# A change to a kernel

A Trainium2 kernel in raw Bass. Each change is traced through the code before it is run; then its result is given, and at the end why.

## The inputs

From the reference program:

~~~python
kernel_name = 'mk_hybrid_d1_jaxref_r8_883c7c'
~~~

The reference program's inputs, by name, type and shape:

~~~text
L0_attn_a_x: float32 [1, 2048, 128]
L0_attn_a_Wq: float32 [128, 128]
L0_attn_a_Wk: float32 [128, 128]
L0_attn_a_Wv: float32 [128, 128]
L0_attn_a_Wo: float32 [128, 128]
L0_attn_a_delta: float32 [128]
L0_attn_a_G1: float32 [128, 64]
L0_attn_a_G2: float32 [64, 128]
L0_attn_a_norm_w: float32 [128]
L0_attn_b_W_q: float32 [128, 128]
L0_attn_b_W_k: float32 [128, 128]
L0_attn_b_W_v: float32 [128, 128]
L0_attn_b_W_b: float32 [128, 4]
L0_attn_b_conv_w_q: float32 [128, 4]
L0_attn_b_conv_w_k: float32 [128, 4]
L0_attn_b_conv_w_v: float32 [128, 4]
L0_attn_b_fir_short_w: float32 [4, 32, 3]
L0_attn_b_fir_long_w: float32 [4, 32, 31]
L0_attn_b_W_fuse1: float32 [512, 256]
L0_attn_b_b_fuse1: float32 [256]
L0_attn_b_W_fuse2: float32 [256, 16]
L0_attn_b_b_fuse2: float32 [16]
L0_attn_b_others_log_tau: float32 [4]
L0_attn_b_norm_w: float32 [32]
L0_attn_b_W_o: float32 [128, 128]
L0_ffn_Wr: float32 [128, 16]
L0_ffn_br: float32 [16]
L0_ffn_W1: float32 [16, 128, 256]
L0_ffn_b1: float32 [16, 256]
L0_ffn_W2: float32 [16, 256, 128]
L0_ffn_b2: float32 [16, 128]
~~~

## The kernel

This version passes the check below. Parts that the changes do not touch are left out, as marked.

~~~python
from contextlib import ExitStack
import concourse.bass as bass
from concourse import mybir
ALU = mybir.AluOpType
ACT = mybir.ActivationFunctionType
AX = mybir.AxisListType.X
F32 = mybir.dt.float32
BF16 = mybir.dt.bfloat16
I32 = mybir.dt.int32
U32 = mybir.dt.uint32
P = 128
NT = 4
N = NT * P
CH = 32
NC = N // CH
LN_EPS = 1e-5
MAX_DECAY = 20.0
Z_MIN = -40.0
EXP_MIN = -80.0
def hybrid_kernel(nc, x, wq, wk, wv, wo, delta, g1, g2, norm_w, bwq, bwk, bwv, bwb, cwq, cwk, cwv, fir_s, fir_l,
                  wf1, bf1, wf2, bf2, log_tau, bnorm_w, bwo, wr, br, w1, b1, w2, b2, out):
    T = x.shape[1]
    NB = T // N
    E, _, HID = w1.shape
    HH = HID // P
    AH, AD = 2, 64
    BH, BD = 4, 32
    CAT = 3 * P
    TAPS = cwq.shape[1]
    HALO = TAPS - 1
    FS, FL = fir_s.shape[2], fir_l.shape[2]
    VHALO = FL - 1
    ctx = ExitStack()
    with ctx:
        def sb(name, shape, dt=F32):
            return ctx.enter_context(nc.sbuf_tensor(name, shape, dt))
        def sem(name):
            return ctx.enter_context(nc.semaphore(name))
        turn_sems = []
        def tsem(*names):
            made = [sem(n) for n in names]
            turn_sems.extend(made)
            return made
        bank = [ctx.enter_context(nc.psum_tensor(f"bank{i}", [P, 512], F32)) for i in range(8)]
        FH, FY = bank[0:2], bank[2]
        M0, M1, M2, M3 = M = bank[3:7]
        STATE = bank[7]
        X = sb("X", [P, T // P, P])
        Wq, Wk, Wv, Wo = (sb(n, [P, P]) for n in ("Wq", "Wk", "Wv", "Wo"))
        G1 = sb("G1", [P, AD])
        G2 = sb("G2", [AD, P])
        bWo, bWb = sb("bWo", [P, P]), sb("bWb", [P, BH])
        Wraw = sb("Wraw", [P, 3, P])
        WrawT = sb("WrawT", [P, 3, P])
        Wtap = sb("Wtap", [P, 3, P])
        WC = sb("WC", [P, TAPS, CAT])
        cw = sb("cw", [P, 3, TAPS])
        firs, firl = sb("firs", [P, FS]), sb("firl", [P, FL])
        Wf1 = sb("Wf1", [P, 4, HID])
        Wf2 = sb("Wf2", [P, HH, 4 * BH])
        bf1c = sb("bf1c", [P, HH])
        W1h, W1l = sb("W1h", [P, E, HID], BF16), sb("W1l", [P, E, HID], BF16)
        W2 = sb("W2", [P, E, HH, P])
        Wr = sb("Wr", [P, E])
        b1rows = sb("b1rows", [E * HH, P])
        b1c = sb("b1c", [P, E * HH])
        b2r = sb("b2r", [E, P])
        brow, bf2row = sb("brow", [1, E]), sb("bf2row", [1, 4 * BH])
        deltac, normc, bnormc = sb("deltac", [P, 1]), sb("normc", [P, 1]), sb("bnormc", [P, 1])
# ... lines 70 to 84 left out
            def __init__(self, s):
                self.st, self.mv = sb(f"st_{s}", [P, NT, 6]), sb(f"mv_{s}", [P, NT, 2])
                self.var, self.rstd = sb(f"var_{s}", [P, NT]), sb(f"rstd_{s}", [P, NT])
                self.xn = sb(f"xn_{s}", [P, NT, P])
                self.var_ready, self.rstd_ready, self.xn_ready = tsem(f"{s}_var", f"{s}_rstd", f"{s}_xn")
# ... lines 90 to 93 left out
        used = [0]
        def cut(shape):
            n = 1
            for d in shape[1:]:
                n *= d
            v = scratch[:, used[0]:used[0] + n]
            used[0] += n
            names = "abc"[:len(shape) - 1]
            if len(names) > 1:
                v = v.rearrange(f"p ({' '.join(names)}) -> p {' '.join(names)}",
                                **{k: d for k, d in zip(names[1:], shape[2:])})
            return v
        z, ez, zl, thq = (cut([P, N]) for _ in range(4))
        qs, ks, lnf, H = (cut([P, N]) for _ in range(4))
        D8, D16, D32, DT = (cut([P, N]) for _ in range(4))
        E8q, E8k, E16, E32, Ei, Et = (cut([P, N]) for _ in range(6))
        q8, k8, qk16, qk32, qi, ki = (cut([P, N]) for _ in range(6))
        Fd = sb("Fd", [P, NC])
        g1T = sb("g1T", [AD, N])
        sg = cut([P, NT, P])
        va = cut([P, NT, P])
        kt = cut([P, NT, P])
        KV = cut([P, 4, NT, AD])
        AT = sb("AT", [P, AH, NT, P])
        SA = sb("SA", [P, NC + 1, AD])
        og, osq = sb("og", [P, NT, P]), sb("osq", [P, NT, P])
        ss, ssr = sb("ss", [P, 32]), sb("ssr", [P, 32])
        oT = sb("oT", [P, N])
        xh, xl = sb("xh", [P, N], BF16), sb("xl", [P, N], BF16)
        acc = sb("acc", [P, NT, P])
        lg = sb("lg", [P, NT, E])
        top = sb("top", [P, NT, 8])
        topi = sb("topi", [P, NT, 8], U32)
        topf = sb("topf", [P, NT, 8])
        gap, th, wa, wb = (sb(n, [P, NT]) for n in ("gap", "th", "wa", "wb"))
        comb, comb2 = sb("comb", [P, NT, E]), sb("comb2", [P, NT, E])
        cT = sb("cT", [E, N])
        h = sb("h", [P, 2, HH, N])
        used[0] = 0
        QB = CAT + BH
        thB = cut([P, NT, QB])
        s2 = cut([P, NT, CAT])
        s2q = cut([P, NT, 2 * P])
        qn, kn, kb, vB = (cut([P, NT, P]) for _ in range(4))
        beta = cut([P, NT, BH])
        VK = cut([P, NT, BH, 2 * BD])
# ... lines 140 to 142 left out
        BA = cut([P, BH, NT, P])
        LT = cut([P, BH, NT, P])
        assert NT * (QB + CAT) >= (BH + 2) * N
        mark, used[0] = used[0], 0
        Tb = cut([P, BH, NT, P])
        Yb = cut([P, 2, NT, P])
        used[0] = mark
        fsT, flT = cut([P, NT, P]), cut([P, NT, P])
        TT = sb("TT", [P, BH, NT, P])
        EH = E // 2
# ... lines 153 to 163 left out
        t3, pr, pv, ls, lsm = (cut(s) for s in ([P, NT, BH], [P, NT, BH], [P, NT, BH], [P, NT, BH, 3], [P, NT, BH]))
        pe_, rs_, cc = cut([P, NT, BH, 3]), cut([P, NT, BH]), cut([P, NT, BH])
        pc = cut([P, NT, BH, 3])
        m1_, m2_, m3_, m4_ = (BA[:, i, :, :] for i in range(4))
        assert used[0] <= scratch.shape[1]
        l_x, l_a, l_b, l_small, l_w1, l_w2 = (sem(n) for n in ("l_x", "l_a", "l_b", "l_small", "l_w1", "l_w2"))
        const_steps, consts, w1_high, w1_split = (sem(n) for n in ("const_steps", "consts", "w1_high", "w1_split"))
        s_rawT, s_rawTs, s_tap, s_tapT, s_tapS, s_b1T, s_itau = (
            sem(n) for n in ("s_rawT", "s_rawTs", "s_tap", "s_tapT", "s_tapS", "s_b1T", "s_itau"))
        zeroed, s_state0 = sem("zeroed"), sem("s_state0")
        stored, arrive, go = sem("stored"), sem("arrive"), (sem("go_even"), sem("go_odd"))
        vstep, mixer_done, moe_done, rms_var, rms_r = tsem("vector_steps", "mixer_done", "moe_done", "rms_var", "rms_r")
        f_xT, f_xTs, f_xl, f_lg, f_gap, f_th, f_comb, f_cT, f_cTs, f_b2, f_b2s, f_up, f_h, f_dn, f_acc = tsem(
            "f_xT", "f_xTs", "f_xl", "f_lg", "f_gap", "f_th", "f_comb", "f_cT", "f_cTs", "f_b2", "f_b2s", "f_up", "f_h",
            "f_dn", "f_acc")
        m_xT, = tsem("m_xT")
        a_proj, a_gate, a_g1s, a_vs, a_z, a_th, a_e, a_lnf, a_zl, a_k, a_q = tsem(
            "a_proj", "a_gate", "a_g1s", "a_vs", "a_z", "a_th", "a_e", "a_lnf", "a_zl", "a_k", "a_q")
        a_H, a_DT, a_D8, a_D16, a_D32, a_exps, a_q8, a_qk, a_ki = tsem(
            "a_H", "a_DT", "a_D8", "a_D16", "a_D32", "a_exps", "a_q8", "a_qk", "a_ki")
        a_sc, a_AT, a_kiT, a_kts, a_KV, a_KVs, a_S, a_o, a_og, a_osq, a_on, a_oT, a_oTs, a_out = tsem(
# ... lines 185 to 202 left out
        def flat(t):
            return t[:, :, :].rearrange("p t d -> p (t d)")
        def tile(t, i):
            return t[:, i * P:(i + 1) * P]
        def heads(t):
            return t[:, :, :].rearrange("p t (h d) -> p (t h) d", d=BD)
        def spread(ap, n):
            return ap.unsqueeze(2).broadcast_to([P, ap.shape[1], n])
        x_dram = x[0].rearrange("(t p) d -> p t d", p=P)
        out_dram = out[0].rearrange("(t p) d -> p t d", p=P)
        MOE_STEPS = 5 + 4 * E + 2
        INV = 4 * BH + 2
        FIR_AT = 6
        GLA_PACE = [1, 1, 6, 5, 5, 5, 5, 5, 5, 4, 5, 4, 5, 4]
        DELTA_PACE = [2, 2, 3, 2, 3] + [1] * 4 + [1] * INV + [1, 1] + [1, 0] * NC + [2, 2, 2, 2, 2, 1, 1, 1, 1, 1]
        def turn(moe, mixer, pace, norm, late=False):
            left = MOE_STEPS if moe else 0
            def moe_steps(count):
                nonlocal left
                for _ in range(min(count, left)):
                    next(moe)
                    left -= 1
# ... lines 225 to 236 left out
        def turn_over(eng, parity):
            eng.drain().then_inc(arrive, 1)
            eng.wait_ge(go[parity], 1)
            eng.drain()
        def all_turns(eng, moe, gla, delta, norm):
            turn(None, None, [], norm(0))
            turn_over(eng, 0)
            turn(None, gla(0, True), GLA_PACE, norm(1))
            turn_over(eng, 1)
            turn(moe(0), gla(1), GLA_PACE, norm(0, True), late=True)
            turn_over(eng, 0)
            with eng.Fori(0, NB - 2) as i:
                turn(moe(i + 1), delta(i), DELTA_PACE, norm(i + 2))
                turn_over(eng, 1)
                turn(moe(i), gla(i + 2), GLA_PACE, norm(i + 1))
                turn_over(eng, 0)
            turn(moe(NB - 1), delta(NB - 2), DELTA_PACE, norm(NB - 1, True), late=True)
            turn_over(eng, 1)
            turn(moe(NB - 2), delta(NB - 1), DELTA_PACE, None)
            turn_over(eng, 0)
            turn(moe(NB - 1), None, [], None)
            eng.drain().then_inc(arrive, 1)
        block = ctx.enter_context(nc.Block())
        @block.sync
        def _(sp):
            sp.dma_start(X[:, :, :], x_dram).then_inc(l_x, 16)
            for t, src in ((Wq, wq), (Wk, wk), (Wv, wv), (Wo, wo), (G1, g1), (G2, g2)):
                sp.dma_start(t[:, :], src).then_inc(l_a, 16)
            col = "(p a) -> p a"
            sp.dma_start(deltac[:, :], delta.rearrange(col, a=1)).then_inc(l_a, 16)
            sp.dma_start(normc[:, :], norm_w.rearrange(col, a=1)).then_inc(l_a, 16)
            for i, (w, c) in enumerate(((bwq, cwq), (bwk, cwk), (bwv, cwv))):
                sp.dma_start(Wraw[:, i, :], w).then_inc(l_b, 16)
                sp.dma_start(cw[:, i, :], c).then_inc(l_b, 16)
            sp.dma_start(Wr[:, :], wr).then_inc(l_small, 16)
            sp.dma_start(brow[:, :], br.rearrange("(a n) -> a n", a=1)).then_inc(l_small, 16)
            sp.dma_start(b1rows[:, :], b1.rearrange("e (m h) -> (e m) h", h=P)).then_inc(l_small, 16)
            sp.dma_start(b2r[:, :], b2).then_inc(l_small, 16)
            sp.dma_start(bWb[:, :], bwb).then_inc(l_small, 16)
            sp.dma_start(bWo[:, :], bwo).then_inc(l_small, 16)
            sp.dma_start(firs[:, :], fir_s.rearrange("h d k -> (h d) k")).then_inc(l_small, 16)
            sp.dma_start(firl[:, :], fir_l.rearrange("h d k -> (h d) k")).then_inc(l_small, 16)
            sp.dma_start(Wf1[:, :, :], wf1.rearrange("(k p) n -> p k n", p=P)).then_inc(l_small, 16)
            sp.dma_start(Wf2[:, :, :], wf2.rearrange("(k p) n -> p k n", p=P)).then_inc(l_small, 16)
            for m in range(HH):
                sp.dma_start(bf1c[:, m:m + 1], bf1[m * P:(m + 1) * P].rearrange(col, a=1)).then_inc(l_small, 16)
            sp.dma_start(bf2row[:, :], bf2.rearrange("(a n) -> a n", a=1)).then_inc(l_small, 16)
            for i in range(BH):
                sp.dma_start(bnormc[i * BD:(i + 1) * BD, :], bnorm_w.rearrange(col, a=1)).then_inc(l_small, 16)
            sp.dma_start(itau[:, :], log_tau.rearrange("(a n) -> a n", a=1).broadcast_to([P, BH])).then_inc(l_small, 16)
            for i in range(2):
                sp.dma_start(W1f[i], w1[i * EH:(i + 1) * EH].rearrange("e d h -> d e h")).then_inc(l_w1, 16)
            def clear(parity):
                sp.wait_ge(arrive, 4)
                for first, count in turn_ranges:
                    sp.sem_clear(range(first, first + count))
                sp.sem_clear(arrive)
                sp.sem_clear(go[1 - parity])
                sp.sem_inc(go[parity], 1)
            def store(b):
                sp.wait_ge(moe_done, 1)
                sp.dma_start(out_dram[:, bass.ds(b * NT, NT), :], X[:, bass.ds(b * NT, NT), :]).then_inc(stored, 16)
            for parity in (0, 1, 0):
                clear(parity)
            with sp.Fori(0, NB - 2) as i:
                clear(1)
                store(i)
                clear(0)
            clear(1)
            store(NB - 2)
            clear(0)
            store(NB - 1)
            sp.wait_ge(stored, 16 * NB)
        N_SMALL = 10 + HH + 1 + BH + 1
        @block.gpsimd
        def _(pool):
            steps = [0]
            def done(ins):
                steps[0] += 1
                ins.then_inc(const_steps, 1)
                pool.wait_ge(const_steps, steps[0])
            def keep(t, pattern, base, cm, fill=0.0, op=ALU.is_ge):
                done(pool.affine_select(out=t, in_=t, compare_op=op, fill=fill, base=base, pattern=pattern,
                                        channel_multiplier=cm))
# ... lines 321 to 324 left out
            done(pool.memset(ones[:, :], 1.0))
            pool.nop().then_inc(consts, 1)
            done(pool.iota(iota_e[:, :].bitcast(I32), pattern=[[1, E]], base=0, channel_multiplier=0))
            done(pool.tensor_copy(iota_e[:, :], iota_e[:, :].bitcast(I32)))
# ... lines 329 to 333 left out
            for m, w in ((m16, 16), (m32, 32)):
# ... lines 335 to 337 left out
                keep(m[:, :, :], [[0, NT], [w, k], [0, w // 2]], w // 2 - 1, -1)
            pool.nop().then_inc(consts, 1)
            def delta_constants():
                for m, v, s in ((upneg, -1.0, -1), (upinc, 1.0, 0)):
                    done(pool.memset(m[:, :, :], v))
                    keep(m[:, :, :], [[0, NT], [1, P]], s, -1)
                    keep(m[:, :, :], [[0, NT], [-CH, P // CH], [0, CH]], 0, 1)
                done(pool.memset(same[:, :], 1.0))
                keep(same[:, :], [[-CH, P // CH], [0, CH]], 0, 1)
                keep(same[:, :], [[CH, P // CH], [0, CH]], CH - 1, -1)
                done(pool.memset(lev[:, :, :], 0.0))
                done(pool.memset(lev0[:, :], 0.0))
                for l in range(4):
                    w = 4 << l
                    left = lev[:, l, :].rearrange("p (k i) -> p k i", i=w)[:, :, 0:w // 2]
                    done(pool.memset(left, 1.0))
                    keep(left, [[-w, P // w], [0, w // 2]], -(w // 2), 1)
                    keep(left, [[w, P // w], [0, w // 2]], w - 1, -1)
                right = lev0[:, :].rearrange("p (k i) -> p k i", i=2)[:, :, 1:2]
                done(pool.memset(right, 1.0))
                keep(right, [[-2, P // 2], [0, 1]], 0, 1)
                keep(right, [[2, P // 2], [0, 1]], 0, -1)
                pool.nop().then_inc(consts, 1)
            def w1_small():
                for i in range(2):
                    pool.wait_ge(w1_high, i + 1)
                    pool.tensor_tensor(W1l[:, i * EH:(i + 1) * EH, :], W1f[i], W1h[:, i * EH:(i + 1) * EH, :],
                                       ALU.subtract).then_inc(w1_split, 1)
            def power(out_, in_, n, waits, done_sem, value=1):
                pool.wait_ge(waits, value)
                pool.tensor_tensor(out_, in_, mhalf[:, 0:n], ALU.pow).then_inc(done_sem, 1)
            def rstd(m):
                power(m.rstd[:, :], m.var[:, :], NT, m.var_ready, m.rstd_ready)
            def norm(b, late=False):
                rstd(mn)
                yield
                yield
            def moe(b):
                rstd(fn)
                for _ in range(MOE_STEPS):
                    yield
            def gla(b, first=False):
                if first:
                    delta_constants()
                for _ in range(len(GLA_PACE) - 1):
                    yield
                pool.wait_ge(a_k, 1)
                pool.wait_ge(a_q, 1)
                pool.wait_ge(a_exps, 2)
                pool.tensor_tensor(ki[:, :], ks[:, :], Et[:, :], ALU.mult).then_inc(a_ki, 1)
                pool.tensor_tensor(qi[:, :], qs[:, :], Ei[:, :], ALU.mult).then_inc(a_ki, 1)
                if first:
                    w1_small()
                power(ssr[:, 0:8], ss[:, 0:8], 8, rms_var, rms_r)
                yield
            def delta(b):
                for _ in range(len(DELTA_PACE) - 1):
                    yield
                pool.tensor_copy(TT[:, :, :, :].rearrange("p h t i -> p (h t) i"),
                                 ident[:, :].unsqueeze(1).broadcast_to([P, BH * NT, P])).then_inc(b_ident, 1)
                power(ssr[:, 0:32], ss[:, 0:32], 32, b_ss, b_rn)
                pool.wait_ge(b_trs, 1)
                taps = [("odd", flB, firl, FL, i) for i in range(1, FL, 2)]
                for i in range(FS):
                    taps.insert(2 * i, ("short", fs, firs, FS, i))
                begun = []
                for k, (name, dst, w, n, i) in enumerate(taps):
                    src = vT[:, VHALO - (n - 1) + i:VHALO - (n - 1) + i + N]
                    if k > 1:
                        pool.wait_ge(pstep, 2 * k - 2)
                    if name in begun:
                        pool.tensor_scalar(tap[:, k % 2, :], src, w[:, i:i + 1], None, ALU.mult).then_inc(pstep, 1)
                        pool.wait_ge(pstep, 2 * k + 1)
                        pool.tensor_tensor(dst, dst, tap[:, k % 2, :], ALU.add).then_inc(pstep, 1)
                    else:
                        pool.tensor_scalar(dst, src, w[:, i:i + 1], None, ALU.mult).then_inc(pstep, 2)
                        begun.append(name)
                pool.wait_ge(pstep, 2 * len(taps))
                pool.drain().then_inc(b_fs, 1)
                power(ssr[:, 0:16], ss[:, 0:16], 16, rms_var, rms_r)
                yield
            all_turns(pool, moe, gla, delta, norm)
        @block.scalar
        def _(act):
            for e0 in range(0, E, 4):
                act.dma_start(W2[:, e0:e0 + 4, :, :].rearrange("p e m n -> p (e m) n"),
                              w2[e0:e0 + 4].rearrange("e (m p) n -> p (e m) n", p=P)).then_inc(l_w2, 16)
            act.wait_ge(l_small, 16 * N_SMALL)
            act.activation(itau[:, :], itau[:, :], ACT.Exp, scale=-1.0).then_inc(s_itau, 1)
            act.wait_ge(s_rawT, 1)
            act.copy(WrawT[:, :, :].rearrange("p i d -> p (i d)"), M1[:, 0:3 * P]).then_inc(s_rawTs, 1)
            act.wait_ge(s_b1T, 1)
            act.copy(b1c[:, :], M3[:, 0:E * HH]).then_inc(s_rawTs, 1)
            for i in range(TAPS):
                act.wait_ge(s_tapT, i + 1)
                act.copy(WC[:, i, :], M2[:, 0:CAT]).then_inc(s_tapS, 1)
            def w1_large():
                act.wait_ge(l_w1, 32)
                for i in range(2):
                    act.copy(W1h[:, i * EH:(i + 1) * EH, :], W1f[i]).then_inc(w1_high, 1)
            def moe(b):
                yield
                act.wait_ge(f_xT, 1)
                act.copy(xTf[:, :], FH[0][:, :]).then_inc(f_xTs, 1)
                act.copy(xh[:, :], FH[0][:, :]).then_inc(f_xTs, 1)
                yield
                yield
                yield
                act.wait_ge(f_gap, 1)
                act.activation(th[:, :], gap[:, :], ACT.Tanh, scale=0.5).then_inc(f_th, 1)
                yield
                for e in range(E + 1):
                    if e < E:
                        for m in range(HH):
                            act.wait_ge(f_up, HH * e + m + 1)
                            if e >= 2 and m == 0:
                                act.wait_ge(f_dn, e - 1)
                            act.activation(h[:, e % 2, m, :], FH[m][:, :], ACT.Gelu,
                                           bias=b1c[:, e * HH + m:e * HH + m + 1]).then_inc(f_h, 1)
                            yield
                    if e == 1:
                        act.wait_ge(f_cT, 1)
                        act.copy(cT[:, :], FY[0:E, :]).then_inc(f_cTs, 1)
                        yield
                    if e:
                        yield
                        yield
                yield
            def norm(b, late=False):
                yield
                act.wait_ge(m_xT, 1)
                act.copy(xT[:, HALO:HALO + N], M0[:, :])
                yield
            def gla(b, first=False):
                act.wait_ge(a_proj, 1)
                act.activation(thq[:, :], M1[:, :], ACT.Tanh, scale=0.5).then_inc(a_th, 1)
                act.wait_ge(a_proj, 3)
                act.copy(flat(va), M3[:, :]).then_inc(a_vs, 1)
                act.wait_ge(a_proj, 4)
                act.copy(g1T[:, :], M0[0:AD, :]).then_inc(a_g1s, 1)
                yield
                act.wait_ge(a_gate, 1)
                act.activation(flat(sg), M3[:, :], ACT.Tanh, scale=0.5).then_inc(a_th, 1)
                yield
                act.preload_act_table_set("natural_log_exp_and_others")
                act.wait_ge(a_z, 1)
                act.activation(ez[:, :], z[:, :], ACT.Exp, scale=-1.0).then_inc(a_e, 1)
                act.wait_ge(a_e, 1)
                act.activation(lnf[:, :], ez[:, :], ACT.Ln, bias=1.0).then_inc(a_lnf, 1)
                act.wait_ge(a_zl, 1)
                act.activation(ks[:, :], zl[:, :], ACT.Exp, scale=-1.0).then_inc(a_k, 1)
                act.wait_ge(a_H, 1)
                act.activation(Ei[:, :], H[:, :], ACT.Exp, scale=-1.0).then_inc(a_exps, 1)
                act.wait_ge(a_DT, 1)
                act.activation(Et[:, :], DT[:, :], ACT.Exp, scale=-1.0).then_inc(a_exps, 1)
                act.activation(Fd[:, :], H[:, CH - 1:N:CH], ACT.Exp, scale=-1.0).then_inc(a_exps, 1)
                act.wait_ge(a_D8, 1)
                act.activation(E8q[:, :], D8[:, :], ACT.Exp, scale=-1.0).then_inc(a_exps, 1)
                act.activation(E8k[:, :], D8[:, :], ACT.Exp).then_inc(a_exps, 1)
                act.wait_ge(a_D16, 2)
                act.activation(E16[:, :], D16[:, :], ACT.Exp, scale=-1.0).then_inc(a_exps, 1)
                act.wait_ge(a_D32, 2)
                act.activation(E32[:, :], D32[:, :], ACT.Exp, scale=-1.0).then_inc(a_exps, 1)
                if first:
                    w1_large()
                yield
                yield
                yield
                yield
                act.wait_ge(a_kiT, 1)
                act.copy(flat(kt), M1[:, :]).then_inc(a_kts, 1)
                yield
                for c, bk in enumerate((M0, M2, M3, M1)):
                    act.wait_ge(a_KV, c + 1)
                    act.copy(KV[:, c, :, :].rearrange("p t d -> p (t d)"), bk[:, 0:NT * AD]).then_inc(a_KVs, 1)
                yield
                yield
                yield
                yield
                act.wait_ge(a_og, 1)
                act.activation(flat(osq), flat(og), ACT.Square).then_inc(a_osq, 1)
                yield
                act.wait_ge(a_oT, 1)
                act.activation(oT[:, :], M1[:, :], ACT.Copy, scale=normc[:, :]).then_inc(a_oTs, 1)
                yield
                yield
            def delta(b):
                for t in range(NT):
                    act.wait_ge(b_conv, t + 1)
                    act.activation(thB[:, t, :], M[(t + 1) % 4][:, 0:QB], ACT.Tanh, scale=0.5).then_inc(b_th, 1)
                    if t % 2:
                        yield
                act.copy(xT[:, 0:HALO], xT[:, N:N + HALO]).then_inc(b_halo, 1)
                act.wait_ge(b_s2, NT)
                act.activation(s2q[:, :, :], s2[:, :, 0:2 * P], ACT.Square).then_inc(b_sq, 1)
                act.activation(vB[:, :, :], s2[:, :, 2 * P:CAT], ACT.Copy, scale=0.5).then_inc(b_v, 1)
                yield
                act.wait_ge(b_tr, 1)
                act.copy(vT[:, VHALO:VHALO + N], M1[:, :]).then_inc(b_trs, 1)
                yield
                for i, (dst, bk) in enumerate(((knT, M2), (kbT, M3), (qT, M0))):
                    act.wait_ge(b_tr, i + 2)
                    act.copy(dst, bk[:, :]).then_inc(b_trs, 1)
                yield
                for _ in range(4):
                    yield
                for u in range(INV):
                    if u < INV - 2:
                        act.wait_ge(b_Y, u + 1)
                        if u > 1:
                            act.wait_ge(b_Z, u - 1)
                        act.copy(flat(Yb[:, u % 2, :, :]), (M1, M3)[u % 2][:, :]).then_inc(b_Ys, 1)
                    yield
                for i, bk in enumerate((M3, M0)):
                    act.wait_ge(b_UW, i + 1)
                    uw = bk[:, :].rearrange("p (g c) -> p g c", c=2 * BD)
                    for j, d in enumerate((Wt, U)):
                        dst = heads(d)[:, 2 * BH * i:2 * BH * (i + 1), :]
                        act.copy(dst, uw[:, :, BD * (1 - j):BD * (2 - j)]).then_inc(b_UWs, 1)
                yield
                act.wait_ge(b_wT, 1)
                act.copy(wT[:, :], M1[:, :]).then_inc(b_wTs, 1)
                yield
                for n in range(NC):
# ... lines 562 to 595 left out
        def _(pe):
            pe.wait_ge(consts, 1)
            pe.wait_ge(l_b, 16 * 6)
            for i in range(3):
                mm = pe.transpose(tile(M1, i), Wraw[:, i, :], ident[:, :])
            mm.then_inc(s_rawT, 1)
            pe.wait_ge(l_small, 16 * N_SMALL)
            pe.transpose(M3[:, 0:E * HH], b1rows[:, :], ident[0:E * HH, 0:E * HH]).then_inc(s_b1T, 1)
            for i in range(TAPS):
                pe.wait_ge(s_tap, i + 1)
# ... lines 606 to 616 left out
            def turn_tiles(dst, src, sig):
                for t in range(NT):
                    mm = pe.transpose(tile(dst, t), src[:, t, :], ident[:, :])
                mm.then_inc(sig, 1)
            xTn = xT[:, HALO:HALO + N]
            def moe(b):
                yield
                pe.wait_ge(fn.xn_ready, 1)
                turn_tiles(FH[0], fn.xn, f_xT)
                yield
                pe.wait_ge(f_xTs, 1)
                for t in range(NT):
                    o = FY[:, t * E:(t + 1) * E]
                    pe.matmul(o, tile(xTf, t), Wr[:, :], start=True, stop=False)
                    mm = pe.matmul(o, ones[:, :], brow[:, :], start=False, stop=True)
                mm.then_inc(f_lg, 1)
                yield
                yield
                yield
                pe.wait_ge(f_xTs, 2)
                pe.wait_ge(f_xl, 1)
                pe.wait_ge(w1_split, 2)
                pe.wait_ge(l_w2, 64)
                for e in range(E + 1):
                    if e < E:
                        for m in range(HH):
                            if e:
                                pe.wait_ge(f_h, HH * (e - 1) + m + 1)
                            o, c = FH[m][:, :], slice(m * P, (m + 1) * P)
                            pe.matmul(o, W1h[:, e, c], xh[:, :], start=True, stop=False)
                            pe.matmul(o, W1h[:, e, c], xl[:, :], start=False, stop=False)
                            pe.matmul(o, W1l[:, e, c], xh[:, :], start=False, stop=True).then_inc(f_up, 1)
                            yield
                    if e == 1:
                        pe.wait_ge(f_comb, 1)
                        for t in range(NT):
                            mm = pe.transpose(FY[0:E, t * P:(t + 1) * P], comb[:, t, :], ident[:, :])
                        mm.then_inc(f_cT, 1)
                        pe.wait_ge(f_cTs, 1)
                        for t in range(NT):
                            mm = pe.matmul(tile(FY, t), tile(cT, t), b2r[:, :], start=True, stop=True)
                        mm.then_inc(f_b2, 1)
                        yield
                    if e:
                        d = e - 1
                        pe.wait_ge(f_h, HH * e)
                        if d:
                            pe.wait_ge(f_acc, d)
                        else:
                            pe.wait_ge(f_b2s, 1)
                        for t in range(NT):
                            for m in range(HH):
                                mm = pe.matmul(tile(FY, t), tile(h[:, d % 2, m, :], t), W2[:, d, m, :],
                                               start=m == 0, stop=m == HH - 1)
                            if t == NT - 1:
                                mm.then_inc(f_dn, 1)
                            if t % 2:
                                yield
                yield
            def norm(b, late=False):
                yield
                pe.wait_ge(mn.xn_ready, 1)
                turn_tiles(M0, mn.xn, m_xT)
                yield
            def gla(b, first=False):
                pe.matmul(M1[:, :], Wq[:, :], xTn, start=True, stop=True).then_inc(a_proj, 1)
                pe.matmul(M2[:, :], Wk[:, :], xTn, start=True, stop=True).then_inc(a_proj, 1)
# ... lines 684 to 828 left out
                def hidden(k, m, src):
                    return pe.matmul((M3, M0)[m][:, :], Wf1[:, k, m * P:(m + 1) * P], src, start=k == 0, stop=k == 3)
# ... lines 831 to 891 left out
        def _(dve):
# ... lines 893 to 909 left out
            def step(ins):
                steps[0] += 1
                ins.then_inc(vstep, 1)
                return steps[0]
            def settle(k=None):
                dve.wait_ge(vstep, steps[0] if k is None else k)
            def xt(b, t):
                return X[:, bass.ds(b * NT + t, 1), :].rearrange("p a d -> p (a d)")
            def xblock(b):
                return X[:, bass.ds(b * NT, NT), :].rearrange("p t d -> p (t d)")
# ... lines 920 to 933 left out
            def norm(b, late=False):
                if late:
                    dve.wait_ge(moe_done, 1)
                yield from layer_norm(mn, b)
                yield
            def residual(sig, bk, b):
                dve.wait_ge(sig, 1)
                dve.tensor_tensor(xblock(b), xblock(b), bk[:, :], ALU.add).then_inc(mixer_done, 1)
            def rms_stats(width, sq):
                nh = P // width * NT
                dve.wait_ge(sq, 1)
                step(dve.tensor_reduce(ss[:, 0:nh], flat(osq).rearrange("p (g d) -> p g d", d=width), AX, ALU.add))
                settle()
                dve.tensor_scalar(ss[:, 0:nh], ss[:, 0:nh], 1.0 / width, LN_EPS, ALU.mult, ALU.add).then_inc(rms_var, 1)
            def rms_apply(width, on_sig):
                nh = P // width * NT
                dve.wait_ge(rms_r, 1)
                v = flat(og).rearrange("p (g d) -> p g d", d=width)
                dve.tensor_tensor(v, v, spread(ssr[:, 0:nh], width), ALU.mult).then_inc(on_sig, 1)
            def moe(b):
                steps[0] = 0
                yield from layer_norm(fn, b)
                yield
                dve.wait_ge(f_xTs, 2)
                dve.tensor_tensor(xl[:, :], FH[0][:, :], xh[:, :], ALU.subtract).then_inc(f_xl, 1)
                dve.wait_ge(fn.xn_ready, 1)
                step(dve.tensor_tensor(flat(acc), xblock(b), flat(fn.xn), ALU.add))
                yield
                dve.wait_ge(f_lg, 1)
                step(dve.tensor_copy(lg[:, :, :].rearrange("p t e -> p (t e)"), FY[:, 0:NT * E]))
                settle()
                for t in range(NT):
                    step(dve.max(top[:, t, :], lg[:, t, :]))
                settle()
                for t in range(NT):
                    step(dve.max_index(topi[:, t, :], top[:, t, :], lg[:, t, :]))
                dve.tensor_tensor(gap[:, :], top[:, :, 0], top[:, :, 1], ALU.subtract).then_inc(f_gap, 1)
                settle()
                step(dve.tensor_copy(topf[:, :, :], topi[:, :, :]))
                yield
                dve.wait_ge(f_th, 1)
                step(dve.tensor_scalar(wa[:, :], th[:, :], 0.5, 0.5, ALU.mult, ALU.add))
                step(dve.tensor_scalar(wb[:, :], th[:, :], -0.5, 0.5, ALU.mult, ALU.add))
                settle()
                for t in range(NT):
                    step(dve.tensor_scalar(comb[:, t, :], iota_e[:, :], topf[:, t, 0:1], wa[:, t:t + 1],
                                           ALU.is_equal, ALU.mult))
                    step(dve.tensor_scalar(comb2[:, t, :], iota_e[:, :], topf[:, t, 1:2], wb[:, t:t + 1],
                                           ALU.is_equal, ALU.mult))
                settle()
                dve.tensor_tensor(comb[:, :, :], comb[:, :, :], comb2[:, :, :], ALU.add).then_inc(f_comb, 1)
                dve.wait_ge(f_comb, 1)
                yield
                for e in range(E + 1):
                    if e > 1:
                        expert(b, e - 2)
                    if e < E:
                        yield
                        yield
                    if e == 1:
                        dve.wait_ge(f_b2, 1)
                        dve.tensor_tensor(flat(acc), flat(acc), FY[:, :], ALU.add).then_inc(f_b2s, 1)
                        yield
                    if e:
                        yield
                        yield
                expert(b, E - 1)
                yield
            def expert(b, d):
                dve.wait_ge(f_dn, d + 1)
                if d:
                    dve.wait_ge(f_acc, d)
                else:
                    dve.wait_ge(f_b2s, 1)
                for t in range(NT):
                    ins = dve.scalar_tensor_tensor(acc[:, t, :] if d < E - 1 else xt(b, t), tile(FY, t),
                                                   comb[:, t, d:d + 1], acc[:, t, :], ALU.mult, ALU.add)
                ins.then_inc(f_acc if d < E - 1 else moe_done, 1)
            def gla(b, first=False):
                if first:
                    steps[0] = 0
                dve.wait_ge(a_proj, 2)
                dve.tensor_scalar(z[:, :], M2[:, :], deltac[:, :], Z_MIN, ALU.add, ALU.max).then_inc(a_z, 1)
                dve.wait_ge(a_th, 1)
                step(dve.tensor_scalar(thq[:, :], thq[:, :], 0.5, 0.5, ALU.mult, ALU.add))
                settle()
                dve.tensor_tensor(qs[:, :], M1[:, :], thq[:, :], ALU.mult).then_inc(a_q, 1)
                yield
# ... lines 1022 to 1028 left out
                def against(dst, width, ref, sig):
                    Hv = H[:, :].rearrange("p (k i) -> p k i", i=width)
                    dv = dst[:, :].rearrange("p (k i) -> p k i", i=width)
                    half = width // 2
                    at = Hv[:, :, ref:ref + 1].broadcast_to([P, N // width, half])
                    dve.tensor_tensor(dv[:, :, half:], Hv[:, :, half:], at, ALU.subtract).then_inc(sig, 1)
                    dve.tensor_tensor(dv[:, :, :half], at, Hv[:, :, :half], ALU.subtract).then_inc(sig, 1)
                HC = H[:, :].rearrange("p (k i) -> p k i", i=CH)
                dve.tensor_tensor(DT[:, :].rearrange("p (k i) -> p k i", i=CH),
                                  HC[:, :, CH - 1:CH].broadcast_to([P, NC, CH]), HC, ALU.subtract).then_inc(a_DT, 1)
                H8 = H[:, :].rearrange("p (k i) -> p k i", i=8)
                dve.tensor_tensor(D8[:, :].rearrange("p (k i) -> p k i", i=8), H8,
                                  H8[:, :, 3:4].broadcast_to([P, N // 8, 8]), ALU.subtract).then_inc(a_D8, 1)
                against(D16, 16, 7, a_D16)
                against(D32, 32, 15, a_D32)
# ... lines 1044 to 1068 left out
                        ins = dve.copy_predicated(dst, m[:, :, :].bitcast(I32), src)
                        if j == 0:
                            step(ins)
                    if j == 0:
                        settle()
                ins.then_inc(a_AT, 1)
                yield
                yield
                yield
                for n in range(NC):
                    t, c = n // 4, n % 4
                    if n < 4:
                        dve.wait_ge(a_KVs, n + 1)
# ... lines 1082 to 1087 left out
                yield
                dve.wait_ge(a_S, NC)
                dve.wait_ge(a_o, 1)
                for hd in range(AH):
# ... lines 1092 to 1249 left out
_INS = ['L0_attn_a_x', 'L0_attn_a_Wq', 'L0_attn_a_Wk', 'L0_attn_a_Wv', 'L0_attn_a_Wo', 'L0_attn_a_delta', 'L0_attn_a_G1',
# ... lines 1251 to 1254 left out
def kernel(**inputs):
# ... lines 1256 to 1261 left out
    for name in _INS:
        a = _np.ascontiguousarray(inputs[name])
        arrays[f"in_{name}"] = a
        args.append(nc.dram_tensor(f"in_{name}", a.shape, _mybir.dt.from_np(a.dtype), kind="ExternalInput").ap())
    shape = inputs['L0_attn_a_x'].shape
    args.append(nc.dram_tensor("out_0", shape, _mybir.dt.float32, kind="ExternalOutput").ap())
# ... lines 1268 to 1271 left out
~~~

## The check

Each version is built for the chip and then run in the instruction-level simulator with its race detector on. The run must end, and the outputs must be finite and agree with the reference within bounds. A version can fail by a data race, a semaphore race, a deadlock, NaN or inf, wrong values, a read of memory that it has not written, or a refusal by the build. The simulator fills memory that was never written with NaN and refuses most reads of bytes that still belong to an earlier tile. The race detector takes semaphore waits and drains, with what follows from them, as order. Queue order serves between TensorE's matmuls and transposes, except in the row-tile case below; on another engine it does not order a compute instruction's write after an earlier compute instruction's read, whatever the distance. It also counts as data races, when nothing orders them, two engines on one PSUM bank and 32-partition quadrant, reads included; two matmuls from different row tiles of one tiling mode into one bank and quadrant; and two Pool instructions in which different Q7 cores both read or both write the same 16 partitions, the cores being counted from each operand's start partition. A wait on an engine's compute instruction covers its earlier compute instructions. Most reads of SBUF or PSUM bytes last written under another tensor's name are refused, padding included.

## Change 1, to the kernel above

~~~diff
--- before.py
+++ after.py
@@ -50,9 +50,6 @@
         G1 = sb("G1", [P, AD])
         G2 = sb("G2", [AD, P])
         bWo, bWb = sb("bWo", [P, P]), sb("bWb", [P, BH])
-        Wraw = sb("Wraw", [P, 3, P])
-        WrawT = sb("WrawT", [P, 3, P])
-        Wtap = sb("Wtap", [P, 3, P])
         WC = sb("WC", [P, TAPS, CAT])
         cw = sb("cw", [P, 3, TAPS])
         firs, firl = sb("firs", [P, FS]), sb("firl", [P, FL])
@@ -60,7 +57,7 @@
         Wf2 = sb("Wf2", [P, HH, 4 * BH])
         bf1c = sb("bf1c", [P, HH])
         W1h, W1l = sb("W1h", [P, E, HID], BF16), sb("W1l", [P, E, HID], BF16)
-        W2 = sb("W2", [P, E, HH, P])
+        W2h, W2l = sb("W2h", [P, E * HH, P], BF16), sb("W2l", [P, E * HH, P], BF16)
         Wr = sb("Wr", [P, E])
         b1rows = sb("b1rows", [E * HH, P])
         b1c = sb("b1c", [P, E * HH])
@@ -103,6 +100,8 @@
                 v = v.rearrange(f"p ({' '.join(names)}) -> p {' '.join(names)}",
                                 **{k: d for k, d in zip(names[1:], shape[2:])})
             return v
+        Wraw, WrawT, Wtap = (cut([P, 3, P]) for _ in range(3))
+        used[0] = 0
         z, ez, zl, thq = (cut([P, N]) for _ in range(4))
         qs, ks, lnf, H = (cut([P, N]) for _ in range(4))
         D8, D16, D32, DT = (cut([P, N]) for _ in range(4))
@@ -114,6 +113,7 @@
         va = cut([P, NT, P])
         kt = cut([P, NT, P])
         KV = cut([P, 4, NT, AD])
+        W2f = cut([P, E * HH, P])
         AT = sb("AT", [P, AH, NT, P])
         SA = sb("SA", [P, NC + 1, AD])
         og, osq = sb("og", [P, NT, P]), sb("osq", [P, NT, P])
@@ -129,6 +129,7 @@
         comb, comb2 = sb("comb", [P, NT, E]), sb("comb2", [P, NT, E])
         cT = sb("cT", [E, N])
         h = sb("h", [P, 2, HH, N])
+        hh, hl = sb("hh", [P, 2, HH, N], BF16), sb("hl", [P, 2, HH, N], BF16)
         used[0] = 0
         QB = CAT + BH
         thB = cut([P, NT, QB])
@@ -167,15 +168,16 @@
         m1_, m2_, m3_, m4_ = (BA[:, i, :, :] for i in range(4))
         assert used[0] <= scratch.shape[1]
         l_x, l_a, l_b, l_small, l_w1, l_w2 = (sem(n) for n in ("l_x", "l_a", "l_b", "l_small", "l_w1", "l_w2"))
-        const_steps, consts, w1_high, w1_split = (sem(n) for n in ("const_steps", "consts", "w1_high", "w1_split"))
+        const_steps, consts, w1_high, w1_split, w2_high, w2_split = (
+            sem(n) for n in ("const_steps", "consts", "w1_high", "w1_split", "w2_high", "w2_split"))
         s_rawT, s_rawTs, s_tap, s_tapT, s_tapS, s_b1T, s_itau = (
             sem(n) for n in ("s_rawT", "s_rawTs", "s_tap", "s_tapT", "s_tapS", "s_b1T", "s_itau"))
         zeroed, s_state0 = sem("zeroed"), sem("s_state0")
         stored, arrive, go = sem("stored"), sem("arrive"), (sem("go_even"), sem("go_odd"))
         vstep, mixer_done, moe_done, rms_var, rms_r = tsem("vector_steps", "mixer_done", "moe_done", "rms_var", "rms_r")
-        f_xT, f_xTs, f_xl, f_lg, f_gap, f_th, f_comb, f_cT, f_cTs, f_b2, f_b2s, f_up, f_h, f_dn, f_acc = tsem(
+        f_xT, f_xTs, f_xl, f_lg, f_gap, f_th, f_comb, f_cT, f_cTs, f_b2, f_b2s, f_up, f_h, f_hl, f_dn, f_acc = tsem(
             "f_xT", "f_xTs", "f_xl", "f_lg", "f_gap", "f_th", "f_comb", "f_cT", "f_cTs", "f_b2", "f_b2s", "f_up", "f_h",
-            "f_dn", "f_acc")
+            "f_hl", "f_dn", "f_acc")
         m_xT, = tsem("m_xT")
         a_proj, a_gate, a_g1s, a_vs, a_z, a_th, a_e, a_lnf, a_zl, a_k, a_q = tsem(
             "a_proj", "a_gate", "a_g1s", "a_vs", "a_z", "a_th", "a_e", "a_lnf", "a_zl", "a_k", "a_q")
@@ -374,13 +376,26 @@
                 yield
             def moe(b):
                 rstd(fn)
-                for _ in range(MOE_STEPS):
-                    yield
+                for _ in range(5):
+                    yield
+                for e in range(E + 1):
+                    if e < E:
+                        for m in range(HH):
+                            pool.wait_ge(f_h, 2 * (HH * e + m + 1))
+                            pool.tensor_tensor(hl[:, e % 2, m, :], h[:, e % 2, m, :], hh[:, e % 2, m, :],
+                                               ALU.subtract).then_inc(f_hl, 1)
+                            yield
+                    if e == 1:
+                        yield
+                    if e:
+                        yield
+                        yield
+                yield
             def gla(b, first=False):
                 if first:
                     delta_constants()
-                for _ in range(len(GLA_PACE) - 1):
-                    yield
+                yield
+                yield
                 pool.wait_ge(a_k, 1)
                 pool.wait_ge(a_q, 1)
                 pool.wait_ge(a_exps, 2)
@@ -388,18 +403,29 @@
                 pool.tensor_tensor(qi[:, :], qs[:, :], Ei[:, :], ALU.mult).then_inc(a_ki, 1)
                 if first:
                     w1_small()
+                yield
+                for _ in range(8):
+                    yield
                 power(ssr[:, 0:8], ss[:, 0:8], 8, rms_var, rms_r)
                 yield
+                yield
+                yield
             def delta(b):
-                for _ in range(len(DELTA_PACE) - 1):
-                    yield
                 pool.tensor_copy(TT[:, :, :, :].rearrange("p h t i -> p (h t) i"),
                                  ident[:, :].unsqueeze(1).broadcast_to([P, BH * NT, P])).then_inc(b_ident, 1)
+                yield
+                yield
                 power(ssr[:, 0:32], ss[:, 0:32], 32, b_ss, b_rn)
+                yield
+                for _ in range(2):
+                    yield
+                for _ in range(4):
+                    yield
                 pool.wait_ge(b_trs, 1)
                 taps = [("odd", flB, firl, FL, i) for i in range(1, FL, 2)]
                 for i in range(FS):
                     taps.insert(2 * i, ("short", fs, firs, FS, i))
+                assert len(taps) <= INV
                 begun = []
                 for k, (name, dst, w, n, i) in enumerate(taps):
                     src = vT[:, VHALO - (n - 1) + i:VHALO - (n - 1) + i + N]
@@ -412,15 +438,23 @@
                     else:
                         pool.tensor_scalar(dst, src, w[:, i:i + 1], None, ALU.mult).then_inc(pstep, 2)
                         begun.append(name)
+                    yield
+                for _ in range(INV - len(taps)):
+                    yield
                 pool.wait_ge(pstep, 2 * len(taps))
                 pool.drain().then_inc(b_fs, 1)
+                for _ in range(2 + 2 * NC + 6):
+                    yield
                 power(ssr[:, 0:16], ss[:, 0:16], 16, rms_var, rms_r)
+                yield
+                yield
+                yield
                 yield
             all_turns(pool, moe, gla, delta, norm)
         @block.scalar
         def _(act):
             for e0 in range(0, E, 4):
-                act.dma_start(W2[:, e0:e0 + 4, :, :].rearrange("p e m n -> p (e m) n"),
+                act.dma_start(W2f[:, HH * e0:HH * (e0 + 4), :],
                               w2[e0:e0 + 4].rearrange("e (m p) n -> p (e m) n", p=P)).then_inc(l_w2, 16)
             act.wait_ge(l_small, 16 * N_SMALL)
             act.activation(itau[:, :], itau[:, :], ACT.Exp, scale=-1.0).then_inc(s_itau, 1)
@@ -435,6 +469,9 @@
                 act.wait_ge(l_w1, 32)
                 for i in range(2):
                     act.copy(W1h[:, i * EH:(i + 1) * EH, :], W1f[i]).then_inc(w1_high, 1)
+            def w2_large():
+                act.wait_ge(l_w2, 16 * E // 4)
+                act.copy(W2h[:, :, :], W2f[:, :, :]).then_inc(w2_high, 1)
             def moe(b):
                 yield
                 act.wait_ge(f_xT, 1)
@@ -452,8 +489,9 @@
                             act.wait_ge(f_up, HH * e + m + 1)
                             if e >= 2 and m == 0:
                                 act.wait_ge(f_dn, e - 1)
-                            act.activation(h[:, e % 2, m, :], FH[m][:, :], ACT.Gelu,
-                                           bias=b1c[:, e * HH + m:e * HH + m + 1]).then_inc(f_h, 1)
+                            bias = b1c[:, e * HH + m:e * HH + m + 1]
+                            act.activation(h[:, e % 2, m, :], FH[m][:, :], ACT.Gelu, bias=bias).then_inc(f_h, 1)
+                            act.activation(hh[:, e % 2, m, :], FH[m][:, :], ACT.Gelu, bias=bias).then_inc(f_h, 1)
                             yield
                     if e == 1:
                         act.wait_ge(f_cT, 1)
@@ -500,6 +538,7 @@
                 act.activation(E32[:, :], D32[:, :], ACT.Exp, scale=-1.0).then_inc(a_exps, 1)
                 if first:
                     w1_large()
+                    w2_large()
                 yield
                 yield
                 yield
@@ -635,13 +674,11 @@
                 yield
                 pe.wait_ge(f_xTs, 2)
                 pe.wait_ge(f_xl, 1)
-                pe.wait_ge(w1_split, 2)
-                pe.wait_ge(l_w2, 64)
                 for e in range(E + 1):
                     if e < E:
                         for m in range(HH):
                             if e:
-                                pe.wait_ge(f_h, HH * (e - 1) + m + 1)
+                                pe.wait_ge(f_h, 2 * (HH * (e - 1) + m + 1))
                             o, c = FH[m][:, :], slice(m * P, (m + 1) * P)
                             pe.matmul(o, W1h[:, e, c], xh[:, :], start=True, stop=False)
                             pe.matmul(o, W1h[:, e, c], xl[:, :], start=False, stop=False)
@@ -659,15 +696,17 @@
                         yield
                     if e:
                         d = e - 1
-                        pe.wait_ge(f_h, HH * e)
+                        pe.wait_ge(f_hl, HH * e)
                         if d:
                             pe.wait_ge(f_acc, d)
                         else:
                             pe.wait_ge(f_b2s, 1)
                         for t in range(NT):
                             for m in range(HH):
-                                mm = pe.matmul(tile(FY, t), tile(h[:, d % 2, m, :], t), W2[:, d, m, :],
-                                               start=m == 0, stop=m == HH - 1)
+                                for k, (hid_part, w_part) in enumerate(((hh, W2h), (hh, W2l), (hl, W2h))):
+                                    mm = pe.matmul(tile(FY, t), tile(hid_part[:, d % 2, m, :], t),
+                                                   w_part[:, HH * d + m, :], start=m == 0 and k == 0,
+                                                   stop=m == HH - 1 and k == 2)
                             if t == NT - 1:
                                 mm.then_inc(f_dn, 1)
                             if t % 2:
@@ -1012,6 +1051,8 @@
             def gla(b, first=False):
                 if first:
                     steps[0] = 0
+                    dve.wait_ge(w2_high, 1)
+                    dve.tensor_tensor(W2l[:, :, :], W2f[:, :, :], W2h[:, :, :], ALU.subtract).then_inc(w2_split, 1)
                 dve.wait_ge(a_proj, 2)
                 dve.tensor_scalar(z[:, :], M2[:, :], deltac[:, :], Z_MIN, ALU.add, ALU.max).then_inc(a_z, 1)
                 dve.wait_ge(a_th, 1)
~~~

### Trace

1. The hunks in order.
 - Wraw, WrawT and Wtap leave their own tensors (3 × 384 fp32 per partition) and become cuts of `scratch`, followed by `used[0] = 0`.
 - W2 (fp32) is replaced by W2h and W2l in BF16. W2f, an fp32 cut of `scratch`, follows KV.
 - hh and hl are added in BF16, shaped like h.
 - w2_high and w2_split are plain semaphores; f_hl is a turn semaphore.
 - Pool: moe gains subtractions into hl. gla and delta have their yields spread out, with the ki/qi work and w1_small moved to the third slot.
 - ACT: the W2 DMA goes to W2f. `w2_large` is added and called in the first gla after `w1_large`. A second Gelu writes hh.
 - PE: the waits on w1_split and l_w2 are removed, the f_h count doubles, the down projection waits on f_hl, and there are three matmuls per (t, m).
 - DVE: at the head of the first gla there is a wait on w2_high and a subtraction into W2l.

2. Sizes. `pe.wait_ge(l_w2, 64)` beside four-expert DMA steps gives 64/16 = 4 DMAs, so E = 16. The moe code uses two FH banks by m, so HH = 2. W2f is then 32 × 128 = 4096 fp32. Cuts before it: 24 × 512 = 12288, then sg, va and kt at 512 each (13824), then KV 4 × 4 × 64 = 1024 (14848). W2f spans 14848 to 18944. The width of `scratch` is in left-out lines and the printed assert tests only the final `used[0]`, so the fit cannot be decided here. Outside scratch, 4608 + 16384 bytes per partition go and 16384 + 8192 come, a growth of 3584 bytes; the total cannot be formed.

3. Do the early cuts collide? Wraw, WrawT and Wtap cover 0 to 1152, the bytes of z, ez and part of zl. Wraw is written by the SP DMA and read under `pe.wait_ge(l_b, 16 * 6)`; WrawT is written by ACT before s_rawTs. First-gla writers of z come after turn 0's `eng.drain().then_inc(arrive, 1)` on every engine, with `sp.wait_ge(arrive, 4)` before go. The setup work on Wraw, WrawT and Wtap is therefore complete before z is written. W2f at 14848 and up is not a gla cut, so its early DMA meets no printed gla buffer. Delta cuts overlap it only in a later turn. The place of W1f is in left-out lines.

4. New operands. The Pool subtraction reads h (fp32) and hh (BF16) in SBUF and writes BF16 in SBUF, with no PSUM involved. The second Gelu reads the same FH bank on ACT as the first and writes SBUF. The three down matmuls have BF16 on both sides; W2h[:, HH*d+m, :] is [128, 128] and `hid_part` is sliced to [128, 128]. Start falls only at m = 0, k = 0 and stop only at m = 1, k = 2, one group per tile of FY. The four tile groups in that bank are issued one after the other on disjoint columns; a later start clears has_written bits only after the earlier tile's accumulation is over. That agrees with the Trainium skill's PSUM page, where first_mm clears bits over the bank but leaves the data.

5. moe counts. ACT increments f_h twice per (e, m). Pool at e = 0, m = 0 waits for 2; at e = 0, m = 1 for 4; at e = 8, m = 0 for 34; at e = 15, m = 1 for 64. The total is 2 × 32 = 64. PE before overwriting FH[0] at e = 1 waits for 2 × (0 + 0 + 1) = 2, both Gelus on that bank. For d = 0 it waits for f_hl ≥ 2, for d = 15 f_hl ≥ 32, the total. Each f_hl increment follows a Pool wait covering h and hh, so hh is covered as well.

6. Is hl overwritten while PE reads it? At e = 2 Pool waits for f_h ≥ 10, whose increments come after ACT's `act.wait_ge(f_dn, e - 1)` with value 1, the completed down product of expert 0. hl slot 0 is free. Does ACT overwrite h before Pool has read it? f_dn ≥ 1 follows PE's f_hl ≥ 2, so Pool has finished slot 0. Both close through f_dn.

7. Pool yields. moe gives 5 + 16 × 2 + 1 + 16 × 2 + 1 = 71, against MOE_STEPS = 5 + 64 + 2 = 71. gla gives 2 + 1 + 8 + 3 = 14 = len(GLA_PACE). For delta, INV = 18 and the entries before it number 9: printed yields are 2 + 1 + 2 + 4 = 9, then 18. After it, 2 + 2·NC + 10 entries remain and the yields are 2 + 2·NC + 6 + 4. The counts agree.

8. Removed PE waits. w1_split and w2_split are incremented in the first gla turn by Pool and DVE; moe(0) is a turn later, after both engines' turn_over drains and the clear. W2l and W1l are complete before PE's first moe if that turn ends. Whether it ends depends on the first gla itself.

9. Trace of the first gla on DVE. Its first two instructions from the generator, after `steps[0] = 0`, are `dve.wait_ge(w2_high, 1)` and the subtraction into W2l. Only after them comes `dve.tensor_scalar(z[:, :], ...).then_inc(a_z, 1)`. w2_high starts at 0. It is incremented on one line only: `act.copy(W2h[:, :, :], W2f[:, :, :]).then_inc(w2_high, 1)` inside `w2_large`.

10. Where does ACT reach `w2_large`? In the setup part of ACT's block it is not called; it is called once, in gla under `if first:`, after w1_large. Ahead of that call in the same straight generator body stand `act.wait_ge(a_z, 1)`, then a_zl, a_H, a_DT, a_D8, a_D16 ≥ 2 and a_D32 ≥ 2. a_z is incremented by the DVE line of step 9, and a_H and the D semaphores hang on z's chain there too.

11. Can another increment free either side? Could a_z have been raised earlier? Turn 0 runs `turn(None, None, [], norm(0))`, with no gla, and a_z is a turn semaphore. Could `turn` interleave something that helps? It interleaves whole generators; norm(1) adds layer-norm steps, and cannot reorder lines within gla. The DVE wait is in program order before the z instruction, so the engine stays there. The ACT queue likewise stays at a_z. DVE waits for w2_high from ACT, and ACT waits for a_z from DVE.

12. Who else stops? Pool waits on a_k, which ACT raises after a_z. No engine reaches turn_over; `arrive` never gets to 4 for that turn and SP stays in `clear`. No data schedule changes this.

13. Weighing. The cycle of steps 9 to 11 is met in the first gla turn on every schedule. The unseen scratch width could instead give a build refusal, but no printed line shows it. The moe accesses, riskiest hl against f_dn, close and are never reached. Forecast: a hang, DVE on w2_high and ACT on a_z.

Verdict before the run: it deadlocks (chance of passing: 3 in 100).

### Result

The version deadlocked.

~~~text
DeadlockException: Deadlock detected!
simulate(): machine quiescent with 61 timeline(s) still parked — deadlock:
  core 0 I-2165: parked on SemWait { wait: SyncWait { sync_type: semaphore, id: 170, ant_name: Some("a_q8"), wait_mode: sem_ge_imm, wait_value: Some(1), wait_reg: None }, receive_overhead_ns: 29 }
  core 0 I-257: parked on SemWait { wait: SyncWait { sync_type: semaphore, id: 162, ant_name: Some("a_k"), wait_mode: sem_ge_imm, wait_value: Some(1), wait_reg: None }, receive_overhead_ns: 8 }
  core 0 I-7448: parked on SemWait { wait: SyncWait { sync_type: semaphore, id: 116, ant_name: Some("w2_high"), wait_mode: sem_ge_imm, wait_value: Some(1), wait_reg: None }, receive_overhead_ns: 7 }
[cut]
~~~

## Trying a fix

Steps 9 to 11 found this fault. The message shows I-7448 parked on w2_high ≥ 1 and I-257 on a_k ≥ 1; the rest is cut. The repair must let DVE raise a_z through a_D32 before it waits, so its W2l subtraction moves behind both.

~~~diff
--- before.py
+++ after.py
@@ -1052,6 +1052,4 @@
                 if first:
                     steps[0] = 0
-                    dve.wait_ge(w2_high, 1)
-                    dve.tensor_tensor(W2l[:, :, :], W2f[:, :, :], W2h[:, :, :], ALU.subtract).then_inc(w2_split, 1)
                 dve.wait_ge(a_proj, 2)
                 dve.tensor_scalar(z[:, :], M2[:, :], deltac[:, :], Z_MIN, ALU.add, ALU.max).then_inc(a_z, 1)
@@ -1083,4 +1081,7 @@
                 against(D16, 16, 7, a_D16)
                 against(D32, 32, 15, a_D32)
+                if first:
+                    dve.wait_ge(w2_high, 1)
+                    dve.tensor_tensor(W2l[:, :, :], W2f[:, :, :], W2h[:, :, :], ALU.subtract).then_inc(w2_split, 1)
                 dve.wait_ge(a_th, 2)
                 step(dve.tensor_scalar(flat(sg), flat(sg), 0.5, 0.5, ALU.mult, ALU.add))
~~~

ACT's printed waits before w2_large end at a_D32 ≥ 2, now raised before DVE waits for w2_high. The first gla can then finish, W2f stays outside its cuts, and the drains of turn_over publish W2l before moe(0). No count or size changes. The remaining risk is what the deadlock hid: the spread Pool slots, f_hl pacing and hidden uses of scratch. These printed counts close, so a pass is likely. Chance of passing: 85 in 100.

The patched version passed the check.

The pass confirms the cycle is gone; the patched version was not run on a chip. It cures the fault, delaying DVE's later first-gla work behind ACT's copies. "must let DVE raise a_z" is too strong: calling `w2_large()` before ACT's `a_z` wait would also break the cycle. "end at a_D32 ≥ 2" is false: `w1_large` still waits for `l_w1` ≥ 32, which DMAs raise. "the rest is cut" passes over one printed line: the message also shows I-2165 parked on `a_q8` ≥ 1. That `a_zl` and `a_H` are raised before the moved wait rests on left-out lines, and the pass bears it out.

## Why change 1 failed

The rule comes from the code: each engine runs its own stream in order, so a wait must not precede an increment that the producer's path to its signal needs. Before the change W2 came straight from DMA under `pe.wait_ge(l_w2, 64)`, with no handshake between engines. A chip would hang too: the Trainium skill's debugging page names unsatisfiable semaphore waits as a cause. Not run on a chip.

The trace in hindsight. The forecast was right, and steps 9 to 11 decided it. The message shows the wait on `w2_high`; no wait on `a_z` is in its printed part, and the pass of the patched version bears out the cycle.

Recounted: 71 yields in Pool's moe, 14 in gla, and a growth of 3584 bytes outside scratch all hold.

Step 2's open doubt on scratch width is settled by the run: the version was built and simulated. Step 3 rested on left-out lines for W1f's place, and step 10 for the producers of `a_zl` and `a_H`; those of the D semaphores, `against` and the DT and D8 lines, are printed. The pass of the patched version settles the moe, hl and W2f accesses for the simulator only.

To carry over. When a step is split between two engines and inserted into their existing streams, check that the consumer's new wait does not stand before an increment that the producer must wait for on its way to signalling.
